# A change to a kernel

A Trainium2 kernel in Tile for eight cores. Each change is traced through the code before it is run; then its result is given, and at the end why.

## The inputs

From the reference program:

~~~python
kernel_name = 'mk_adaln_d1_jaxref_r4_a2eb44'
~~~

The reference program's inputs, by name, type and shape, before any split over the cores:

~~~text
L0_attn_x: bfloat16 [8, 1024, 256]
L0_attn_wq: bfloat16 [256, 256]
L0_attn_aq: bfloat16 [16, 256]
L0_attn_bq: bfloat16 [256, 16]
L0_attn_wk: bfloat16 [256, 256]
L0_attn_ak: bfloat16 [16, 256]
L0_attn_bk: bfloat16 [256, 16]
L0_attn_wv: bfloat16 [256, 256]
L0_attn_av: bfloat16 [16, 256]
L0_attn_bv: bfloat16 [256, 16]
L0_attn_wo: bfloat16 [256, 256]
L0_attn_ao: bfloat16 [16, 256]
L0_attn_bo: bfloat16 [256, 16]
L0_ffn_Wg: bfloat16 [4, 256]
L0_ffn_bg: bfloat16 [4]
L0_ffn_Wi: bfloat16 [1024, 256]
L0_ffn_Wo: bfloat16 [256, 1024]
L0_ffn_A: bfloat16 [4, 4, 256]
L0_ffn_B: bfloat16 [4, 1024, 4]
L0_c: bfloat16 [8, 256]
L0_wmod: bfloat16 [256, 1536]
~~~

## The kernel

This version passes the check below.

~~~python
import concourse.bass as bass
from concourse import mybir
BF = mybir.dt.bfloat16
F32 = mybir.dt.float32
ALU = mybir.AluOpType
AF = mybir.ActivationFunctionType
AX = mybir.AxisListType
PSUM = bass.MemoryType.PSUM
CW = 256
ORDER = (1, 0, 2, 3)
FIN = [(2, 3), (0, 1), (4, 5), (6,), (7,)]
SHIFT = 40.0
LAG = 2
def input_shard_spec():
    b = ("core_a", "core_b", "hbm")
    return {"L0_attn_x": (b, None, None), "L0_c": (b, None)}
def kernel(tc, ins, outs):
    nc = tc.nc
    out = outs[0]
    x = ins["L0_attn_x"]
    ctxs = []
    def pool(*a, **k):
        p = tc.tile_pool(*a, **k)
        ctxs.append(p)
        return p.__enter__()
    cst = pool(name="cst", bufs=1)
    big = pool(name="big", bufs=1)
    wk_ = pool(name="work", bufs=2)
    pp = pool(name="pp", bufs=20)
    ps_c = pool(name="ps_c", bufs=1, space=PSUM)
    ps_a = pool(name="ps_a", bufs=7, space=PSUM)
    pe_cols = [0]
    def width(o):
        n = 1
        for d in o.shape[1:]:
            n *= d
        return n
    def mm(o, **k):
        pe_cols[0] += width(o)
        return nc.tensor.matmul(o, **k)
    def tr(o, i, idn):
        pe_cols[0] += width(o)
        return nc.tensor.transpose(o, i, idn)
    xs = big.tile([128, 8, 256], BF, name="xs")
    def ldx(a, b):
        nc.sync.dma_start(out=xs[:, a:b, :], in_=x[:, a * 128:b * 128].rearrange("o (t p) d -> p (o t) d", p=128))
    c2 = cst.tile([2, 128], BF, name="c2")
    wmod = big.tile([128, 2, 1536], BF, name="wmod")
    wsrc = ins["L0_wmod"].rearrange("(k p) n -> p k n", p=128)
    wraw = {n: big.tile([128, 2, 256], BF, name="w" + n) for n in "qkvo"}
    Aall = cst.tile([128, 256], BF, name="Aall")
    Ball = cst.tile([128, 2, 4, 32], BF, name="Ball")
    warm = cst.tile([1, 8], F32, name="warm")
    ones = cst.tile([128, 512], BF, name="ones")
    ident = cst.tile([128, 128], BF, name="ident")
    zer = cst.tile([128, 240], BF, name="zer")
    nc.vector.memset(zer[:], 0.0)
    nc.vector.memset(Ball[:], 0.0)
    nc.vector.memset(warm[:], 0.0)
    nc.vector.memset(ones[:], 1.0)
    nc.vector.memset(Aall[:], 0.0)
    nc.gpsimd.affine_select(out=ident[:], in_=ones[:, 0:128], compare_op=ALU.is_equal, fill=0.0, base=0,
                            pattern=[[-1, 128]], channel_multiplier=1)
    def lda(n, eng):
        i = "qkvo".index(n)
        eng.dma_start(out=Aall[32 * i:32 * i + 16, :], in_=ins["L0_attn_a" + n][:, :])
    def ldb(n, eng):
        i = "qkvo".index(n)
        eng.dma_start(out=Ball[:, :, i, 0:16], in_=ins["L0_attn_b" + n].rearrange("(t p) r -> p t r", p=128))
    def ldw(n):
        nc.sync.dma_start(out=wraw[n][:], in_=ins["L0_attn_w" + n].rearrange("(t p) d -> p t d", p=128))
    ldx(2, 4)
    nc.sync.dma_start(out=c2[:], in_=ins["L0_c"].rearrange("o (k p) -> (o k) p", k=2))
    ldb("q", nc.scalar)
    ldb("k", nc.scalar)
    nc.scalar.activation(warm[:], warm[:], AF.Exp)
    ldb("v", nc.scalar)
    ldb("o", nc.scalar)
    nc.sync.dma_start(out=wmod[:, :, 0:512], in_=wsrc[:, :, 0:512])
    ldw("q")
    lda("q", nc.sync)
    ldw("k")
    lda("k", nc.sync)
    ldx(0, 2)
    ldw("v")
    lda("v", nc.sync)
    ldx(4, 8)
    lda("o", nc.sync)
    ldw("o")
    nc.sync.dma_start(out=wmod[:, :, 512:1536], in_=wsrc[:, :, 512:1536])
    WiS = big.tile([128, 8, 256], BF, name="WiS")
    nc.sync.dma_start(out=WiS[:], in_=ins["L0_ffn_Wi"].rearrange("(p j) d -> p j d", j=8))
    WoS = big.tile([128, 2, 1024], BF, name="WoS")
    nc.sync.dma_start(out=WoS[:], in_=ins["L0_ffn_Wo"].rearrange("(t p) f -> p t f", p=128))
    GA = cst.tile([128, 256], BF, name="GA")
    nc.gpsimd.memset(GA[:], 0.0)
    nc.sync.dma_start(out=GA[0:4, :], in_=ins["L0_ffn_Wg"][:, :])
    nc.sync.dma_start(out=GA[4:20, :], in_=ins["L0_ffn_A"].rearrange("e r d -> (e r) d"))
    Bf = cst.tile([128, 4, 8, 4], BF, name="Bf")
    nc.sync.dma_start(out=Bf[:], in_=ins["L0_ffn_B"].rearrange("e (p j) r -> p e j r", j=8))
    bgb = cst.tile([128, 4], BF, name="bgb")
    nc.sync.dma_start(out=bgb[:], in_=ins["L0_ffn_bg"][:].partition_broadcast(128))
    pj = cst.tile([128, 4], F32, name="pj")
    pmask = cst.tile([128, 2], F32, name="pmask")
    nc.gpsimd.memset(pj[:], 1.0)
    nc.gpsimd.affine_select(out=pj[:], in_=pj[:], pattern=[[-32, 4]], compare_op=ALU.is_ge, fill=0.0, base=0,
                            channel_multiplier=1)
    nc.gpsimd.affine_select(out=pj[:], in_=pj[:], pattern=[[32, 4]], compare_op=ALU.is_ge, fill=0.0, base=15,
                            channel_multiplier=-1)
    nc.vector.tensor_reduce(pmask[:, 0:1], pj[:], AX.X, ALU.add)
    nc.vector.tensor_scalar(pmask[:, 1:2], pmask[:, 0:1], -1.0, 1.0, ALU.mult, ALU.add)
    thr = cst.tile([128, 4, 4], F32, name="thr")
    nc.vector.memset(thr[:], 1.2e-38)
    for e in range(1, 4):
        nc.vector.memset(thr[:, e, 0:e], 0.0)
    mhalf = cst.tile([128, 2], F32, name="mhalf")
    nc.vector.memset(mhalf[:], -0.5)
    V = big.tile([128, 8, 16, 17], BF, name="V")
    lo_t = [cst.tile([128, len(f), 128], BF, name=f"lo{i}") for i, f in enumerate(FIN)]
    Bp2 = [cst.tile([128, 8, 128], BF, name=f"Bp2{i}") for i in range(2)]
    sT = cst.tile([128, 2, 2], BF, name="sT")
    def mk_silu():
        th = cst.tile([2, 128], F32, name="th")
        nc.scalar.activation(th[:], c2[:], AF.Tanh, scale=0.5)
        sl = cst.tile([2, 128], F32, name="sl")
        nc.vector.scalar_tensor_tensor(sl[:], th[:], 1.0, c2[:], ALU.add, ALU.mult)
        sl2 = cst.tile([2, 2, 128], BF, name="sl2")
        nc.vector.tensor_scalar(sl2[:, 0, :], sl[:], 0.5, None, ALU.mult)
        nc.vector.scalar_tensor_tensor(sl2[:, 1, :], sl[:], 0.5, sl2[:, 0, :], ALU.mult, ALU.subtract)
        sT_ps = ps_a.tile([128, 4], BF, name="sT_ps", tag="a")
        for hl in range(2):
            tr(sT_ps[:, 2 * hl:2 * hl + 2], sl2[:, hl, :], ident[0:2, 0:2])
        nc.vector.tensor_copy(sT[:], sT_ps[:].rearrange("p (a b) -> p a b", a=2))
    modc = cst.tile([128, 8], F32, name="modc")
    def mod_cols(first, col0):
        ps = ps_a.tile([128, 4], F32, name="modps", tag="a")
        for jj in range(2):
            for dt in range(2):
                for k in range(2):
                    for hl in range(2):
                        mm(ps[:, 2 * jj + dt:2 * jj + dt + 1],
                                         lhsT=wmod[:, k, (first + jj) * 256 + dt * 128:(first + jj) * 256 + dt * 128 + 128],
                                         rhs=sT[:, hl, k:k + 1], start=(k + hl == 0), stop=(k + hl == 2))
        nc.vector.tensor_copy(modc[:, col0:col0 + 2], ps[:, 0:2])
        nc.vector.tensor_scalar(modc[:, col0 + 2:col0 + 4], ps[:, 2:4], 1.0, None, ALU.add)
    hT = big.tile([128, 2, 1024], BF, name="hT")
    h2T = big.tile([128, 2, 1024], BF, name="h2T")
    x2 = big.tile([128, 8, 256], F32, name="x2")
    def ln_stats(src, ts):
        n = len(ts)
        mv = wk_.tile([128, 2, 2], F32, name="mv", bufs=4)
        for i, t in enumerate(ts):
            st = wk_.tile([128, 6], F32, name="st", bufs=4)
            nc.vector.bn_stats(st[:], src[:, t, :])
            nc.vector.bn_aggr(mv[:, i, :], st[:])
        ve = wk_.tile([128, 2], F32, name="ve", bufs=4)
        nc.gpsimd.tensor_scalar(ve[:, 0:n], mv[:, 0:n, 1], 1.0, 1e-5, ALU.mult, ALU.add)
        rs = wk_.tile([128, 2], F32, name="rs", bufs=4)
        nc.gpsimd.tensor_tensor(rs[:, 0:n], ve[:, 0:n], mhalf[:, 0:n], ALU.pow)
        return mv, rs
    def ln_norm(src, ts, mv, rs):
        xn = wk_.tile([128, 2, 256], BF, name="xn", bufs=4)
        for i, t in enumerate(ts):
            nc.vector.tensor_scalar(xn[:, i, :], src[:, t, :], mv[:, i, 0:1], rs[:, i:i + 1], ALU.subtract, ALU.mult)
        return xn
    def ln_tr(xn, ts, dst, mcol, act=False):
        n = len(ts)
        if act:
            pst = [ps_a.tile([128, 256], BF, name="lnps", tag="a") for _ in range(2)]
        else:
            ps = ps_a.tile([128, 2, 256], BF, name="lnps", tag="a")
            pst = [ps[:, dt] for dt in range(2)]
        for dt in range(2):
            for i in range(n):
                tr(pst[dt][:, i * 128:(i + 1) * 128], xn[:, i, dt * 128:(dt + 1) * 128], ident[:])
        for dt in range(2):
            sc, bi = modc[:, mcol + 2 + dt:mcol + 3 + dt], modc[:, mcol + dt:mcol + dt + 1]
            o = dst[:, dt, ts[0] * 128:(ts[-1] + 1) * 128]
            if act and dt == 1:
                nc.scalar.activation(o, pst[dt][:, 0:128 * n], AF.Identity, scale=sc, bias=bi)
            else:
                nc.vector.tensor_scalar(o, pst[dt][:, 0:128 * n], sc, bi, ALU.mult, ALU.add)
    Bt = cst.tile([128, 256], BF, name="Bt")
    WT = {}
    def mk_bt(lo, hi):
        bt_ps = ps_a.tile([128, 256], BF, name="bt_ps", tag="a")
        for ot in range(2):
            tr(bt_ps[lo:hi, ot * 128:(ot + 1) * 128],
                                Ball[:, ot, lo // 32:hi // 32].rearrange("p a b -> p (a b)"), ident[:])
        nc.scalar.mul(Bt[lo:hi], bt_ps[lo:hi], 1.0 / 16.0)
    def mkw(n):
        i = "qkvo".index(n)
        ps = ps_a.tile([128, 2, 256], F32, name="wps", tag="a")
        for dt in range(2):
            for ot in range(2):
                mm(ps[:, dt, ot * 128:(ot + 1) * 128], lhsT=wraw[n][:, ot, dt * 128:(dt + 1) * 128],
                                 rhs=ident[:], start=(dt + ot == 0), stop=False)
        for dt in range(2):
            mm(ps[:, dt, :], lhsT=Aall[32 * i:32 * i + 16, dt * 128:(dt + 1) * 128],
                             rhs=Bt[32 * i:32 * i + 16, :], start=False, stop=(dt == 1))
        WT[n] = big.tile([128, 2, 256], BF, name="WT" + n)
        return ps
    qT = big.tile([128, 2, 1024], BF, name="qT")
    kX = [big.tile([128, 2, 1024], BF, name=f"kX{i}") for i in range(2)]
    def proj(n, c, pro=False):
        sl_ = slice(c * CW, (c + 1) * CW)
        if n == "k" and pro:
            p = [ps_a.tile([128, 256], F32, name="kp", tag="a") for _ in range(2)]
            for mt in range(2):
                for k in range(2):
                    mm(p[mt][:], lhsT=WT[n][:, k, mt * 128:(mt + 1) * 128], rhs=hT[:, k, sl_], start=(k == 0), stop=(k == 1))
            for par in range(2):
                nc.vector.tensor_scalar(kX[par][:, 0, sl_], p[0][:], pmask[:, par:par + 1], None, ALU.mult)
                nc.scalar.activation(kX[par][:, 1, sl_], p[1][:], AF.Copy, scale=pmask[:, par:par + 1])
            return
        p = ps_a.tile([128, 2, 256], F32, name=n + "p", tag="a")
        for mt in range(2):
            for k in range(2):
                if n == "v":
                    mm(p[:, mt, :], lhsT=hT[:, k, c * CW + mt * 128:c * CW + (mt + 1) * 128],
                                     rhs=WT["v"][:, k, :], start=(k == 0), stop=(k == 1))
                else:
                    mm(p[:, mt, :], lhsT=WT[n][:, k, mt * 128:(mt + 1) * 128],
                                     rhs=hT[:, k, sl_], start=(k == 0), stop=(k == 1))
        if n == "q":
            if pro:
                nc.scalar.copy(qT[:, :, sl_], p[:])
            else:
                nc.vector.tensor_copy(qT[:, :, sl_], p[:])
        elif n == "k" and not pro:
            kf = wk_.tile([128, 2, 256], BF, name="kf")
            nc.vector.tensor_copy(kf[:], p[:])
            for par in range(2):
                nc.gpsimd.tensor_scalar(kX[par][:, :, sl_], kf[:], pmask[:, par:par + 1], None, ALU.mult)
        else:
            nc.vector.tensor_copy(V[:, 2 * c:2 * c + 2, :, 0:16], p[:].rearrange("p t (h d) -> p t h d", d=16))
    def g_proj(c):
        ts = (2 * c, 2 * c + 1)
        mv, rs = ln_stats(xs, ts)
        yield
        yield
        xn = ln_norm(xs, ts, mv, rs)
        yield
        ln_tr(xn, ts, hT, 0)
        yield
        proj("k", c)
        yield
        proj("q", c)
        yield
        proj("v", c)
        yield
    quads = []
    for c in ORDER:
        for t in (2 * c, 2 * c + 1):
            order = [t] + list(range(t))
            for n, kb in enumerate(order):
                quads.append((t, kb, n == 0, n == len(order) - 1))
    Sx, Px, cns, cxs = {}, {}, {}, [None]
    def q_scores(u):
        t, kb, first, last = quads[u]
        Sx[u] = [ps_a.tile([128, 2, 2, 128], F32, name="S", tag="a") for _ in range(4)]
        for mt in range(2):
            for par in range(2):
                for j in range(4):
                    r = slice(32 * j, 32 * j + 32)
                    nc.tensor.matmul(Sx[u][j][:, mt, par, :], lhsT=kX[par][r, mt, kb * 128:(kb + 1) * 128],
                                     rhs=qT[r, mt, t * 128:(t + 1) * 128], start=True, stop=True)
    def q_exp(u):
        t, kb, first, last = quads[u]
        S = Sx.pop(u)
        Px[u] = []
        for j in range(4):
            P = pp.tile([128, 4, 128], BF, name="P")
            Px[u].append(P)
            nc.scalar.activation(P[:], S[j][:].rearrange("p m r q -> p (m r) q"), AF.Exp, scale=0.25, bias=-SHIFT)
            if kb == t:
                nc.gpsimd.affine_select(out=P[:], in_=P[:], pattern=[[0, 4], [1, 128]],
                                        compare_op=ALU.is_ge, fill=0.0, base=0, channel_multiplier=-1)
    def q_pv(u):
        t, kb, first, last = quads[u]
        Ps = Px.pop(u)
        if first:
            cxs[0] = ps_c.tile([128, 512], F32, name="cx")
        cx = cxs[0][:, 0:272].rearrange("p (j m r e) -> p j m r e", j=4, m=2, r=2)
        for j in range(4):
            for m in range(2):
                for par in range(2):
                    i = 2 * m + par
                    nc.tensor.matmul(cx[:, j, m, par, :], lhsT=Ps[j][:, i, :], rhs=V[:, kb, 8 * m + 2 * j + par, :],
                                     start=(first and j + i == 0), stop=(last and j + i == 6), skip_group_check=True)
        if last:
            rc = wk_.tile([128, 4, 2, 2], F32, name="rc")
            nc.vector.reciprocal(rc[:], cx[:, :, :, :, 16])
            cn = cns[t] = wk_.tile([128, 2, 4, 2, 16], BF, name="cn", bufs=4)
            for m in range(2):
                nc.vector.tensor_tensor(cn[:, m], cx[:, :, m, :, 0:16],
                                        rc[:, :, m].unsqueeze(3).to_broadcast([128, 4, 2, 16]), ALU.mult)
            for i, f in enumerate(FIN):
                if f[-1] == t:
                    gens.append(g_finish(i))
    gsb = cst.tile([128, 2, 256], F32, name="gsb")
    WiT = big.tile([128, 2, 8, 128], BF, name="WiT")
    WoT = big.tile([128, 8, 256], BF, name="WoT")
    GAT = cst.tile([128, 2, 20], BF, name="GAT")
    BT = [big.tile([128, 8, 128], BF, name=f"BT{i}") for i in range(2)]
    flock = []
    half = [0]
    done = set()
    def g_prep():
        mod_cols(3, 4)
        srep = cst.tile([128, 2, 2, 128], BF, name="srep")
        nc.gpsimd.tensor_copy(srep[:], sT[:].unsqueeze(3).to_broadcast([128, 2, 2, 128]))
        yield
        yield
        graw = cst.tile([128, 512], F32, name="graw")
        for i, j in enumerate((2, 5)):
            gp = ps_a.tile([128, 256], F32, name="gp", tag="a")
            for k in range(2):
                for hl in range(2):
                    mm(gp[:], lhsT=srep[:, hl, k, :], rhs=wmod[:, k, j * 256:(j + 1) * 256],
                       start=(k + hl == 0), stop=(k + hl == 2))
            nc.vector.tensor_copy(graw[:, i * 256:(i + 1) * 256], gp[:])
            yield
        gm = cst.tile([128, 512], F32, name="gm")
        sg = cst.tile([128, 512], F32, name="sg")
        nc.vector.tensor_scalar(sg[:], graw[:], 0.0, 2.0, ALU.is_ge, ALU.mult)
        nc.vector.scalar_tensor_tensor(gm[:], graw[:], -1.0, graw[:], ALU.mult, ALU.max)
        nc.vector.tensor_scalar(gm[:], gm[:], 0.25, None, ALU.max)
        nc.vector.scalar_tensor_tensor(gsb[:].rearrange("p a b -> p (a b)"), sg[:], -1.0, gm[:], ALU.add, ALU.mult)
        yield
        ps = mkw("o")
        nc.vector.tensor_tensor(WT["o"][:], ps[:], gsb[:, 0:1, :].to_broadcast([128, 2, 256]), ALU.mult)
        done.add("out")
        yield
        for k in range(2):
            ps = ps_a.tile([128, 8, 128], BF, name="wips", tag="a")
            for j in range(8):
                tr(ps[:, j, :], WiS[:, j, k * 128:(k + 1) * 128], ident[:])
            nc.vector.tensor_copy(WiT[:, k], ps[:])
            yield
        ps = ps_a.tile([128, 2, 128], BF, name="gaps", tag="a")
        for k in range(2):
            tr(ps[:, k, :], GA[:, k * 128:(k + 1) * 128], ident[:])
        nc.vector.tensor_copy(GAT[:], ps[:, :, 0:20])
        Bs = Bf[:].rearrange("p e j r -> p j e r")
        v4 = lambda i, o0: Bp2[i][:, :, o0:o0 + 16].rearrange("p j (e r) -> p j e r", r=4)
        nc.gpsimd.tensor_copy(v4(0, 0), Bs)
        nc.gpsimd.tensor_copy(v4(1, 16), Bs)
        nc.gpsimd.tensor_scalar(v4(1, 0), Bs, -1.0, None, ALU.mult)
        yield
        for jh in range(2):
            ps = ps_a.tile([128, 4, 256], BF, name="wops", tag="a")
            for j in range(4):
                for t in range(2):
                    src = WoS[:, t, :].rearrange("p (q j) -> p j q", j=8)[:, jh * 4 + j, :]
                    tr(ps[:, j, t * 128:(t + 1) * 128], src, ident[:])
            nc.vector.tensor_tensor(WoT[:, jh * 4:(jh + 1) * 4, :], ps[:], gsb[:, 1:2, :].to_broadcast([128, 4, 256]), ALU.mult)
            yield
        for i in range(2):
            ps = ps_a.tile([128, 8, 128], BF, name="btps", tag="a")
            for j in range(8):
                tr(ps[:, j, :], Bp2[i][:, j, :], ident[:])
            nc.vector.tensor_copy(BT[i][:], ps[:])
            yield
        done.add("ffn")
    every = [big.tile([128, 8, 256 * len(f)], BF, name=f"ev{i}") for i, f in enumerate(FIN)]
    obs = [big.tile([128, len(f), 256], BF, name=f"ob{i}") for i, f in enumerate(FIN)]
    def dummy(n, w=512):
        d = ps_a.tile([128, 512], F32, name="warmup", tag="a")
        for _ in range(n):
            mm(d[:, 0:w], lhsT=ones[:, 0:128], rhs=ones[:, 0:w], start=True, stop=True)
    def g_finish(fi):
        ts = FIN[fi]
        n = len(ts)
        W = 128 * n
        tsl = slice(ts[0], ts[-1] + 1)
        hs = slice(ts[0] * 128, (ts[-1] + 1) * 128)
        tail = fi == len(FIN) - 1
        yield
        if not tail:
            yield
        while "out" not in done:
            yield
        cT = wk_.tile([128, 2, 256], BF, name="cT")
        ps2 = ps_a.tile([128, 2, 2, 128], BF, name="cps2", tag="a")
        for i, t in enumerate(ts):
            for k in range(2):
                tr(ps2[:, k, i, :], cns[t][:, k].rearrange("p j r d -> p (j r d)"), ident[:])
        nc.vector.tensor_copy(cT[:, :, 0:W], ps2[:, :, 0:n].rearrange("p k t q -> p k (t q)"))
        if tail:
            dummy(2)
        yield
        op = ps_a.tile([128, 2, 256], F32, name="op", tag="a")
        for i in range(n):
            for k in range(2):
                mm(op[:, i, :], lhsT=cT[:, k, i * 128:(i + 1) * 128], rhs=WT["o"][:, k, :],
                                 start=(k == 0), stop=(k == 1))
        nc.vector.tensor_tensor(x2[:, tsl, :], op[:, 0:n], xs[:, tsl, :], ALU.add)
        if tail:
            dummy(12)
        yield
        mv, rs = ln_stats(x2, ts)
        yield
        if not tail:
            yield
        xn = ln_norm(x2, ts, mv, rs)
        yield
        ln_tr(xn, ts, h2T, 4, act=tail)
        yield
        while "ffn" not in done:
            yield
        rp = ps_a.tile([128, 2, 20], F32, name="rp", tag="a")
        for i, t in enumerate(ts):
            for k in range(2):
                mm(rp[:, i, :], lhsT=h2T[:, k, t * 128:(t + 1) * 128], rhs=GAT[:, k, :],
                                 start=(k == 0), stop=(k == 1))
        nf = 512 // W
        def f_base(ps, b):
            for f in range(nf):
                for k in range(2):
                    mm(ps[:, f, :], lhsT=WiT[:, k, nf * b + f, :], rhs=h2T[:, k, hs],
                                     start=(f + k == 0), stop=False)
        def f_lora(ps, b, s):
            for f in range(nf):
                mm(ps[:, f, :], lhsT=BT[s][:, nf * b + f, :], rhs=lT[:, 0:W], start=False,
                                 stop=(f == nf - 1), skip_group_check=(s == 1))
        if tail:
            St = [ps_a.tile([128, nf, W], F32, name="Sf", tag="a") for _ in range(2)]
            for b in range(2):
                f_base(St[b], b)
            dummy(4)
        sh = [128, n, 4]
        R = wk_.tile([128, 2, 20], F32, name="R", bufs=3)
        L = wk_.tile([128, 2, 4], F32, name="L")
        nc.vector.tensor_tensor(L[:, 0:n], rp[:, 0:n, 0:4], bgb[:].unsqueeze(1).to_broadcast(sh), ALU.add)
        nc.vector.tensor_copy(R[:, 0:n, 4:20], rp[:, 0:n, 4:20])
        Ln = L[:, 0:n]
        D = wk_.tile([128, 2, 4, 4], F32, name="D")
        nc.vector.tensor_tensor(D[:, 0:n], Ln.unsqueeze(2).to_broadcast([128, n, 4, 4]),
                                Ln.unsqueeze(3).to_broadcast([128, n, 4, 4]), ALU.subtract)
        m1 = wk_.tile([128, 2], F32, name="m1")
        nc.vector.tensor_reduce(m1[:, 0:n], Ln, AX.X, ALU.max)
        nc.vector.tensor_tensor(D[:, 0:n], D[:, 0:n], thr[:].unsqueeze(1).to_broadcast([128, n, 4, 4]), ALU.is_ge)
        d = wk_.tile([128, 2, 4], F32, name="d")
        nc.vector.tensor_tensor(d[:, 0:n], Ln, m1[:, 0:n].unsqueeze(2).to_broadcast(sh), ALU.subtract)
        rank = wk_.tile([128, 2, 4], F32, name="rank")
        nc.vector.tensor_reduce(rank[:, 0:n], D[:, 0:n], AX.X, ALU.add)
        ex = wk_.tile([128, 2, 2, 4], F32, name="ex")
        if tail:
            nc.scalar.activation(ex[:, 0, 0:n], d[:, 0:n], AF.Exp)
        lo = lo_t[fi]
        rk4 = rank[:, 0:n].unsqueeze(3).to_broadcast([128, n, 4, 4])
        low = R[:, 0:n, 4:20].rearrange("p t (e r) -> p t e r", r=4)
        for s in range(2):
            nc.vector.scalar_tensor_tensor(lo[:, :, 16 * s:16 * s + 16].rearrange("p t (e r) -> p t e r", r=4), rk4, float(s),
                                           low, ALU.is_equal, ALU.mult)
        yield
        if not tail:
            yield
            nc.scalar.activation(ex[:, 0, 0:n], d[:, 0:n], AF.Exp)
        lps = ps_a.tile([128, 2, 128], BF, name="lps", tag="a")
        for i in range(n):
            tr(lps[:, i, :], lo[:, i, :], ident[:])
        lT = wk_.tile([128, 256], BF, name="lT")
        nc.vector.tensor_copy(lT[:, 0:W], lps[:, 0:n].rearrange("p t q -> p (t q)"))
        nc.vector.scalar_tensor_tensor(ex[:, 1, 0:n], rank[:, 0:n], 1.0, ex[:, 0, 0:n], ALU.is_equal, ALU.mult)
        zr = wk_.tile([128, 2, 2], F32, name="zr", bufs=3)
        nc.vector.tensor_reduce(zr[:, :, 0:n], ex[:, :, 0:n], AX.X, ALU.add)
        w = wk_.tile([128, 2, 2], F32, name="w", bufs=3)
        nc.vector.reciprocal(w[:, 0, 0:n], zr[:, 0, 0:n])
        if tail:
            nc.vector.tensor_tensor(w[:, 1, 0:n], w[:, 0, 0:n], zr[:, 1, 0:n], ALU.mult)
        else:
            rrep = wk_.tile([128, 2, 128], BF, name="rrep")
            for i in range(n):
                nc.vector.tensor_scalar(rrep[:, i, :], ones[:, 0:128], zr[:, 1, i:i + 1], None, ALU.mult)
            yield
            rb_ps = ps_a.tile([128, 256], F32, name="rb_ps", tag="a")
            for i in range(n):
                mm(rb_ps[:, i * 128:(i + 1) * 128], lhsT=rrep[:, i, :], rhs=ident[:], start=True, stop=True)
            rb = wk_.tile([128, 256], BF, name="rb")
            nc.vector.tensor_copy(rb[:, 0:W], rb_ps[:, 0:W])
            rbb = rb[:, 0:W].unsqueeze(1).to_broadcast([128, nf, W])
        rr = [wk_.tile([128, 8, W], BF, name=f"rr{s}{n}") for s in range(2)]
        if not tail:
            yield
            while flock:
                yield
            flock.append(fi)
            for b in range(8 // nf):
                while half[0]:
                    yield
                ps = ps_a.tile([128, nf, W], F32, name="fps", tag="a")
                js = slice(nf * b, nf * b + nf)
                f_base(ps, b)
                f_lora(ps, b, 0)
                nc.vector.tensor_scalar(rr[0][:, js, :], ps[:], 0.0, None, ALU.max)
                yield
                f_lora(ps, b, 1)
                nc.vector.scalar_tensor_tensor(rr[1][:, js, :], ps[:], 0.0, rbb, ALU.max, ALU.mult)
                nc.gpsimd.tensor_tensor(rr[0][:, js, :], rr[0][:, js, :], rr[1][:, js, :], ALU.add)
                yield
            yield
            po = ps_a.tile([128, 2, 256], F32, name="po", tag="a")
            for i in range(n):
                for jh in range(2):
                    for j in range(4 * jh, 4 * jh + 4):
                        mm(po[:, i, :], lhsT=rr[0][:, j, i * 128:(i + 1) * 128], rhs=WoT[:, j, :],
                                         start=(j == 0), stop=(j == 7))
                    yield
            for i in range(n):
                nc.vector.scalar_tensor_tensor(obs[fi][:, i, :], po[:, i, :], w[:, 0, i:i + 1], x2[:, ts[i], :], ALU.mult, ALU.add)
            flock.pop()
        else:
            for s in range(2):
                for b in range(2):
                    f_lora(St[b], b, s)
                    o = rr[s][:, nf * b:nf * b + nf, :]
                    if (s + b) % 2 == 0:
                        nc.scalar.activation(o, St[b][:], AF.Relu)
                    else:
                        nc.vector.tensor_scalar(o, St[b][:], 0.0, None, ALU.max)
            for i in range(n):
                pos = []
                for s in range(2):
                    po = ps_a.tile([128, 256], F32, name="po", tag="a")
                    pos.append(po)
                    for j in range(8):
                        mm(po[:], lhsT=rr[s][:, j, i * 128:(i + 1) * 128], rhs=WoT[:, j, :],
                                         start=(j == 0), stop=(j == 7))
                tm = wk_.tile([128, 256], F32, name="tm")
                nc.vector.scalar_tensor_tensor(tm[:], pos[0][:], w[:, 0, i:i + 1], x2[:, ts[i], :], ALU.mult, ALU.add)
                nc.vector.scalar_tensor_tensor(obs[fi][:, i, :], pos[1][:], w[:, 1, i:i + 1], tm[:], ALU.mult, ALU.add)
        cc.remote_dma_broadcast_einops(every[fi][:], obs[fi][:].rearrange("p t d -> p (t d)"), remote_sem=cc.sems[fi],
                                       repeat="R p f -> S p R f")
    E = mybir.EngineType
    with tc.collective(replica_groups=[list(range(8))], shared_outs=[e[:] for e in every], sems=len(FIN)) as cc:
        with tc.manual_schedule(engines={E.PE, E.Activation, E.DVE, E.Pool}):
            gens = []
            c0, c1 = ORDER[0], ORDER[1]
            t0, t1 = (2 * c0, 2 * c0 + 1), (2 * c1, 2 * c1 + 1)
            dummy(9)
            st0 = ln_stats(xs, t0)
            mk_silu()
            mk_bt(0, 64)
            xn0 = ln_norm(xs, t0, *st0)
            mod_cols(0, 0)
            dummy(2)
            psq = mkw("q")
            nc.scalar.copy(WT["q"][:], psq[:])
            st1 = ln_stats(xs, t1)
            psk = mkw("k")
            nc.vector.tensor_copy(WT["k"][:], psk[:])
            dummy(2)
            ln_tr(xn0, t0, hT, 0, act=True)
            mk_bt(64, 128)
            dummy(3)
            proj("q", c0, pro=True)
            proj("k", c0, pro=True)
            xn1 = ln_norm(xs, t1, *st1)
            psv = mkw("v")
            nc.vector.tensor_copy(WT["v"][:], psv[:])
            ln_tr(xn1, t1, hT, 0)
            dummy(2)
            q_scores(0)
            q_exp(0)
            proj("k", c1, pro=True)
            dummy(2)
            proj("v", c0)
            q_scores(1)
            q_exp(1)
            nc.gpsimd.memset(V[:, :, :, 16:17], 1.0)
            proj("v", c1)
            dummy(2)
            q_scores(2)
            for i in range(2):
                nc.gpsimd.memset(Bp2[i][:], 0.0)
            for i in range(len(FIN)):
                nc.gpsimd.memset(lo_t[i][:], 0.0)
            def phase():
                for e in list(gens):
                    try:
                        next(e)
                    except StopIteration:
                        gens.remove(e)
            def g_q(c):
                proj("q", c)
                yield
            pjg = {c: g_proj(c) for c in ORDER[2:]}
            pjg[c1] = g_q(c1)
            gens += [pjg[c1], pjg[ORDER[2]], g_prep()]
            PAD = 1900
            for u in range(2, len(quads) + LAG):
                pe_cols[0] = 0
                if u < len(quads):
                    q_exp(u)
                phase()
                if u + 1 < len(quads):
                    cn_ = quads[u + 1][0] // 2
                    if cn_ in pjg:
                        e = pjg.pop(cn_)
                        if e in gens:
                            for _ in e:
                                pass
                            gens.remove(e)
                        if cn_ == ORDER[2]:
                            gens.append(pjg[ORDER[3]])
                    q_scores(u + 1)
                q_pv(u - LAG)
                half[0] = 1
                phase()
                half[0] = 0
                while u < len(quads) and pe_cols[0] < PAD and not quads[u - LAG][3]:
                    mm(cxs[0][:, 272:512], lhsT=ones[:, 0:128], rhs=zer[:], start=False, stop=False, skip_group_check=True)
            while gens:
                phase()
        for i, f in enumerate(FIN):
            cc.wait_inc(cc.sems[i], 16, acquire=[every[i][:]])
            for k, t in enumerate(f):
                nc.sync.dma_start(out=out[:, t * 128:(t + 1) * 128, :].rearrange("r p d -> p r d"),
                                  in_=every[i][:, :, k * 256:(k + 1) * 256])
    for p in reversed(ctxs):
        p.__exit__(None, None, None)
~~~

## The check

Each version is built for the chip and then run in the instruction-level simulator with its race detector on. The run must end, and the outputs must be finite and agree with the reference within bounds. A version can fail by a data race, a semaphore race, a deadlock, NaN or inf, wrong values, a read of memory that it has not written, or a refusal by the build. The simulator fills memory that was never written with NaN and refuses most reads of bytes that still belong to an earlier tile. Tile gives a tile its slot at its first write; tiles of one tag take their slots in the order in which the code first writes them, while other ready work may be reordered; a deadlock over slots is found when the kernel is built. The race detector takes semaphore waits and drains, with what follows from them, as order. Queue order serves between TensorE's matmuls and transposes, except in the row-tile case below; on another engine it does not order a compute instruction's write after an earlier compute instruction's read, whatever the distance. It also counts as data races, when nothing orders them, two engines on one PSUM bank and 32-partition quadrant, reads included; two matmuls from different row tiles of one tiling mode into one bank and quadrant; and two Pool instructions in which different Q7 cores both read or both write the same 16 partitions, the cores being counted from each operand's start partition. A wait on an engine's compute instruction covers its earlier compute instructions. Most reads of SBUF or PSUM bytes last written under another tensor's name are refused, padding included.

## Change 1, to the kernel above

~~~diff
--- before.py
+++ after.py
@@ -7,9 +7,11 @@
 AX = mybir.AxisListType
 PSUM = bass.MemoryType.PSUM
 CW = 256
-ORDER = (1, 0, 2, 3)
-FIN = [(2, 3), (0, 1), (4, 5), (6,), (7,)]
-SHIFT = 40.0
+ORDER = (1, 2, 0, 3)
+FIN = [(2, 3), (4, 5), (0, 1), (6,), (7,)]
+SHIFT = 24.0
+HIGH = 100.0
+LOW = 46.0
 LAG = 2
 def input_shard_spec():
     b = ("core_a", "core_b", "hbm")
@@ -109,13 +111,35 @@
                             channel_multiplier=-1)
     nc.vector.tensor_reduce(pmask[:, 0:1], pj[:], AX.X, ALU.add)
     nc.vector.tensor_scalar(pmask[:, 1:2], pmask[:, 0:1], -1.0, 1.0, ALU.mult, ALU.add)
+    inj = cst.tile([128, 2], F32, name="inj")
+    ij = cst.tile([128, 2, 4], F32, name="ij")
+    nc.gpsimd.memset(ij[:], 1.0)
+    nc.gpsimd.affine_select(out=ij[:], in_=ij[:], pattern=[[16, 2], [-32, 4]], compare_op=ALU.is_equal, fill=0.0, base=-16,
+                            channel_multiplier=1)
+    nc.vector.tensor_reduce(inj[:], ij[:], AX.X, ALU.add)
+    injq = cst.tile([128, 2], F32, name="injq")
+    nc.vector.tensor_scalar(injq[:], inj[:], -4.0 * SHIFT, None, ALU.mult)
+    notinj = cst.tile([128, 2], F32, name="notinj")
+    nc.vector.tensor_scalar(notinj[:], inj[:], -1.0, 1.0, ALU.mult, ALU.add)
+    bo = cst.tile([128, 2, 16], BF, name="bo")
+    nc.gpsimd.memset(bo[:], 1.0)
+    nc.gpsimd.affine_select(out=bo[:], in_=bo[:], pattern=[[128, 2], [-16, 16]], compare_op=ALU.is_ge, fill=0.0, base=0,
+                            channel_multiplier=1)
+    nc.gpsimd.affine_select(out=bo[:], in_=bo[:], pattern=[[-128, 2], [16, 16]], compare_op=ALU.is_ge, fill=0.0, base=15,
+                            channel_multiplier=-1)
+    neg = cst.tile([128, 128], BF, name="neg")
+    nc.gpsimd.memset(neg[:], -1e30)
+    nc.gpsimd.affine_select(out=neg[:], in_=neg[:], pattern=[[1, 128]], compare_op=ALU.is_ge, fill=0.0, base=-1,
+                            channel_multiplier=-1)
+    mn = cst.tile([128, 2, 2, 128], BF, name="mn")
+    nc.gpsimd.memset(mn[:], 0.0)
     thr = cst.tile([128, 4, 4], F32, name="thr")
     nc.vector.memset(thr[:], 1.2e-38)
     for e in range(1, 4):
         nc.vector.memset(thr[:, e, 0:e], 0.0)
     mhalf = cst.tile([128, 2], F32, name="mhalf")
     nc.vector.memset(mhalf[:], -0.5)
-    V = big.tile([128, 8, 16, 17], BF, name="V")
+    Vc = [big.tile([128, 2, 16, 17], BF, name=f"V{c}") for c in range(4)]
     lo_t = [cst.tile([128, len(f), 128], BF, name=f"lo{i}") for i, f in enumerate(FIN)]
     Bp2 = [cst.tile([128, 8, 128], BF, name=f"Bp2{i}") for i in range(2)]
     sT = cst.tile([128, 2, 2], BF, name="sT")
@@ -200,40 +224,95 @@
                              rhs=Bt[32 * i:32 * i + 16, :], start=False, stop=(dt == 1))
         WT[n] = big.tile([128, 2, 256], BF, name="WT" + n)
         return ps
-    qT = big.tile([128, 2, 1024], BF, name="qT")
-    kX = [big.tile([128, 2, 1024], BF, name=f"kX{i}") for i in range(2)]
-    def proj(n, c, pro=False):
-        sl_ = slice(c * CW, (c + 1) * CW)
-        if n == "k" and pro:
-            p = [ps_a.tile([128, 256], F32, name="kp", tag="a") for _ in range(2)]
-            for mt in range(2):
-                for k in range(2):
-                    mm(p[mt][:], lhsT=WT[n][:, k, mt * 128:(mt + 1) * 128], rhs=hT[:, k, sl_], start=(k == 0), stop=(k == 1))
-            for par in range(2):
-                nc.vector.tensor_scalar(kX[par][:, 0, sl_], p[0][:], pmask[:, par:par + 1], None, ALU.mult)
-                nc.scalar.activation(kX[par][:, 1, sl_], p[1][:], AF.Copy, scale=pmask[:, par:par + 1])
-            return
+    kX01 = [big.tile([128, 2, 512], BF, name=f"kX01{i}") for i in range(2)]
+    kXc = {c: [big.tile([128, 2, 256], BF, name=f"kX{c}{i}") for i in range(2)] for c in (2, 3)}
+    qXc = [[big.tile([128, 2, 256], BF, name=f"qX{c}{i}") for i in range(2)] for c in range(4)]
+    def kx(par, kb):
+        if kb < 4:
+            return kX01[par][:, :, kb * 128:(kb + 1) * 128]
+        return kXc[kb // 2][par][:, :, (kb % 2) * 128:(kb % 2 + 1) * 128]
+    def qx(par, t):
+        return qXc[t // 2][par][:, :, (t % 2) * 128:(t % 2 + 1) * 128]
+    def proj_mm(p, n, mt, cols):
+        for k in range(2):
+            mm(p, lhsT=WT[n][:, k, mt * 128:(mt + 1) * 128], rhs=hT[:, k, cols], start=(k == 0), stop=(k == 1))
+    def proj_v(c, act=False):
+        p = ps_a.tile([128, 2, 256], F32, name="vp", tag="a")
+        for mt in range(2):
+            for k in range(2):
+                mm(p[:, mt, :], lhsT=hT[:, k, c * CW + mt * 128:c * CW + (mt + 1) * 128],
+                   rhs=WT["v"][:, k, :], start=(k == 0), stop=(k == 1))
+        o, i = Vc[c][:, :, :, 0:16], p[:].rearrange("p t (h d) -> p t h d", d=16)
+        if act:
+            nc.scalar.copy(o, i)
+        else:
+            nc.vector.tensor_copy(o, i)
+    def split(dst, src, ic):
+        for par in range(2):
+            nc.vector.tensor_scalar(dst[par][:], src[:], pmask[:, par:par + 1], ic[:, par:par + 1], ALU.mult, ALU.add)
+    def proj_f(n, c):
         p = ps_a.tile([128, 2, 256], F32, name=n + "p", tag="a")
         for mt in range(2):
-            for k in range(2):
-                if n == "v":
-                    mm(p[:, mt, :], lhsT=hT[:, k, c * CW + mt * 128:c * CW + (mt + 1) * 128],
-                                     rhs=WT["v"][:, k, :], start=(k == 0), stop=(k == 1))
-                else:
-                    mm(p[:, mt, :], lhsT=WT[n][:, k, mt * 128:(mt + 1) * 128],
-                                     rhs=hT[:, k, sl_], start=(k == 0), stop=(k == 1))
-        if n == "q":
-            if pro:
-                nc.scalar.copy(qT[:, :, sl_], p[:])
-            else:
-                nc.vector.tensor_copy(qT[:, :, sl_], p[:])
-        elif n == "k" and not pro:
-            kf = wk_.tile([128, 2, 256], BF, name="kf")
-            nc.vector.tensor_copy(kf[:], p[:])
-            for par in range(2):
-                nc.gpsimd.tensor_scalar(kX[par][:, :, sl_], kf[:], pmask[:, par:par + 1], None, ALU.mult)
-        else:
-            nc.vector.tensor_copy(V[:, 2 * c:2 * c + 2, :, 0:16], p[:].rearrange("p t (h d) -> p t h d", d=16))
+            proj_mm(p[:, mt, :], n, mt, slice(c * CW, (c + 1) * CW))
+        f = wk_.tile([128, 2, 256], BF, name=n + "f")
+        nc.vector.tensor_copy(f[:], p[:])
+        return f
+    def g_exact(t, banks=None):
+        mx = wk_.tile([128, 4, 4], F32, name="mx")
+        for kb in [t] + list(range(t)):
+            for jp in (0, 2):
+                ps = banks[:2] if banks else [ps_a.tile([128, 4, 128], F32, name="Sn", tag="a") for _ in range(2)]
+                if kb == t:
+                    for p in ps:
+                        mm(p[:], lhsT=ident[:], rhs=neg[:].unsqueeze(1).to_broadcast([128, 4, 128]), start=True, stop=False,
+                           skip_group_check=True)
+                for mt in range(2):
+                    for par in range(2):
+                        for j in (jp, jp + 1):
+                            r = slice(32 * j, 32 * j + 32)
+                            nc.tensor.matmul(ps[j - jp][:, 2 * mt + par, :], lhsT=qx(par, t)[r, mt, :],
+                                             rhs=kx(par, kb)[r, mt, :], start=(kb != t), stop=True, skip_group_check=True)
+                for j in (jp, jp + 1):
+                    if kb == t:
+                        nc.vector.tensor_reduce(mx[:, j, :], ps[j - jp][:], AX.X, ALU.max)
+                    else:
+                        m2 = wk_.tile([128, 4], F32, name="m2")
+                        nc.vector.tensor_reduce(m2[:], ps[j - jp][:], AX.X, ALU.max)
+                        nc.vector.tensor_tensor(mx[:, j, :], mx[:, j, :], m2[:], ALU.max)
+                yield
+        for par in range(2):
+            o = mn[:, par].rearrange("p m (j r) -> p m j r", r=32)[:, :, :, 16 * (1 - par)]
+            nc.vector.tensor_scalar(o, mx[:].rearrange("p j (m r) -> p m j r", r=2)[:, :, :, par], 4.0 * SHIFT, -1.0,
+                                    ALU.add, ALU.mult)
+        yield
+        ps = banks[2] if banks else ps_a.tile([128, 2, 2, 128], BF, name="mnT", tag="a")
+        for par in range(2):
+            for mt in range(2):
+                tr(ps[:, par, mt, :], mn[:, par, mt, :], ident[:])
+        for par in range(2):
+            nc.vector.scalar_tensor_tensor(qx(par, t), qx(par, t), notinj[:, par:par + 1], ps[:, par], ALU.mult, ALU.add)
+        yield
+    kmx = cst.tile([16, 1], F32, name="kmx")
+    kbs = cst.tile([16, 1], F32, name="kbs")
+    flg = {c: cst.tile([1, 1], mybir.dt.int32, name=f"flg{c}") for c in (1, 2, 3)}
+    def flag(c, qm):
+        kc = wk_.tile([16, 1], F32, name="kc")
+        nc.vector.scalar_tensor_tensor(kc[:], kmx[:], 1.0 / (16.0 * HIGH * HIGH), kbs[:], ALU.mult, ALU.max)
+        vi = wk_.tile([16, 1], BF, name="vi")
+        nc.vector.tensor_scalar(vi[:], qm, kc[:], 1.0, ALU.mult, ALU.is_ge)
+        return vi
+    def flag_mm(c, vi):
+        ps = ps_a.tile([1, 1], F32, name="vps", tag="a")
+        mm(ps[:], lhsT=vi[:], rhs=ones[0:16, 0:1], start=True, stop=True)
+        nc.vector.tensor_copy(flg[c][:], ps[:])
+    def guard(c):
+        rv = nc.values_load(flg[c][0:1, 0:1], min_val=0, max_val=16)
+        banks = [ps_a.tile([128, 4, 128], F32, name="Sn", tag="a") for _ in range(2)]
+        banks.append(ps_a.tile([128, 2, 2, 128], BF, name="mnT", tag="a"))
+        with tc.If(rv > 0):
+            for t in (2 * c, 2 * c + 1):
+                for _ in g_exact(t, banks):
+                    pass
     def g_proj(c):
         ts = (2 * c, 2 * c + 1)
         mv, rs = ln_stats(xs, ts)
@@ -243,11 +322,31 @@
         yield
         ln_tr(xn, ts, hT, 0)
         yield
-        proj("k", c)
-        yield
-        proj("q", c)
-        yield
-        proj("v", c)
+        kf = proj_f("k", c)
+        sk = wk_.tile([128, 2, 256], BF, name="sk")
+        nc.gpsimd.tensor_tensor(sk[:], kf[:], kf[:], ALU.mult)
+        yield
+        split(kXc[c], kf, inj)
+        qf = proj_f("q", c)
+        sq = wk_.tile([128, 2, 256], BF, name="sq")
+        nc.gpsimd.tensor_tensor(sq[:], qf[:], qf[:], ALU.mult)
+        yield
+        split(qXc[c], qf, injq)
+        proj_v(c)
+        yield
+        yield
+        ps = ps_a.tile([16, 2, 256], F32, name="nps", tag="a")
+        for i, f in enumerate((sk, sq)):
+            for mt in range(2):
+                mm(ps[:, i, :], lhsT=bo[:, mt, :], rhs=f[:, mt, :], start=(mt == 0), stop=(mt == 1))
+        nm = wk_.tile([16, 2], F32, name="nm")
+        nc.vector.tensor_reduce(nm[:], ps[:], AX.X, ALU.max)
+        nc.vector.tensor_tensor(kmx[:], kmx[:], nm[:, 0:1], ALU.max)
+        vi = flag(c, nm[:, 1:2])
+        yield
+        yield
+        flag_mm(c, vi)
+        yield
         yield
     quads = []
     for c in ORDER:
@@ -259,12 +358,13 @@
     def q_scores(u):
         t, kb, first, last = quads[u]
         Sx[u] = [ps_a.tile([128, 2, 2, 128], F32, name="S", tag="a") for _ in range(4)]
-        for mt in range(2):
-            for par in range(2):
-                for j in range(4):
-                    r = slice(32 * j, 32 * j + 32)
-                    nc.tensor.matmul(Sx[u][j][:, mt, par, :], lhsT=kX[par][r, mt, kb * 128:(kb + 1) * 128],
-                                     rhs=qT[r, mt, t * 128:(t + 1) * 128], start=True, stop=True)
+        for jp in (0, 2):
+            for mt in range(2):
+                for par in range(2):
+                    for j in (jp, jp + 1):
+                        r = slice(32 * j, 32 * j + 32)
+                        nc.tensor.matmul(Sx[u][j][:, mt, par, :], lhsT=kx(par, kb)[r, mt, :],
+                                         rhs=qx(par, t)[r, mt, :], start=True, stop=True)
     def q_exp(u):
         t, kb, first, last = quads[u]
         S = Sx.pop(u)
@@ -272,7 +372,7 @@
         for j in range(4):
             P = pp.tile([128, 4, 128], BF, name="P")
             Px[u].append(P)
-            nc.scalar.activation(P[:], S[j][:].rearrange("p m r q -> p (m r) q"), AF.Exp, scale=0.25, bias=-SHIFT)
+            nc.scalar.activation(P[:], S[j][:].rearrange("p m r q -> p (m r) q"), AF.Exp, scale=0.25)
             if kb == t:
                 nc.gpsimd.affine_select(out=P[:], in_=P[:], pattern=[[0, 4], [1, 128]],
                                         compare_op=ALU.is_ge, fill=0.0, base=0, channel_multiplier=-1)
@@ -286,7 +386,7 @@
             for m in range(2):
                 for par in range(2):
                     i = 2 * m + par
-                    nc.tensor.matmul(cx[:, j, m, par, :], lhsT=Ps[j][:, i, :], rhs=V[:, kb, 8 * m + 2 * j + par, :],
+                    nc.tensor.matmul(cx[:, j, m, par, :], lhsT=Ps[j][:, i, :], rhs=Vc[kb // 2][:, kb % 2, 8 * m + 2 * j + par, :],
                                      start=(first and j + i == 0), stop=(last and j + i == 6), skip_group_check=True)
         if last:
             rc = wk_.tile([128, 4, 2, 2], F32, name="rc")
@@ -537,8 +637,7 @@
     with tc.collective(replica_groups=[list(range(8))], shared_outs=[e[:] for e in every], sems=len(FIN)) as cc:
         with tc.manual_schedule(engines={E.PE, E.Activation, E.DVE, E.Pool}):
             gens = []
-            c0, c1 = ORDER[0], ORDER[1]
-            t0, t1 = (2 * c0, 2 * c0 + 1), (2 * c1, 2 * c1 + 1)
+            t0, t1 = (2, 3), (0, 1)
             dummy(9)
             st0 = ln_stats(xs, t0)
             mk_silu()
@@ -552,25 +651,81 @@
             psk = mkw("k")
             nc.vector.tensor_copy(WT["k"][:], psk[:])
             dummy(2)
-            ln_tr(xn0, t0, hT, 0, act=True)
+            xn1 = ln_norm(xs, t1, *st1)
+            pst = [ps_a.tile([128, 512], BF, name="lnps", tag="a") for _ in range(2)]
+            for ts, xn in ((t0, xn0), (t1, xn1)):
+                for dt in range(2):
+                    for i, t in enumerate(ts):
+                        tr(pst[dt][:, t * 128:(t + 1) * 128], xn[:, i, dt * 128:(dt + 1) * 128], ident[:])
+            nc.vector.tensor_scalar(hT[:, 0, 0:512], pst[0][:], modc[:, 2:3], modc[:, 0:1], ALU.mult, ALU.add)
+            nc.scalar.activation(hT[:, 1, 0:512], pst[1][:], AF.Identity, scale=modc[:, 3:4], bias=modc[:, 1:2])
             mk_bt(64, 128)
-            dummy(3)
-            proj("q", c0, pro=True)
-            proj("k", c0, pro=True)
-            xn1 = ln_norm(xs, t1, *st1)
+            hs_ps = ps_a.tile([128, 2], F32, name="hs_ps", tag="a")
+            for dt in range(2):
+                for i in range(2):
+                    mm(hs_ps[:, dt:dt + 1], lhsT=xn1[:, i, dt * 128:(dt + 1) * 128], rhs=ones[:, 0:1], start=(i == 0), stop=(i == 1))
+            dummy(2)
+            kp = [ps_a.tile([128, 512], F32, name="kp", tag="a") for _ in range(2)]
+            for mt in range(2):
+                proj_mm(kp[mt][:], "k", mt, slice(0, 512))
+            qp = [ps_a.tile([128, 256], F32, name="qp", tag="a") for _ in range(2)]
+            for mt in range(2):
+                proj_mm(qp[mt][:], "q", mt, slice(256, 512))
+            sk0 = cst.tile([128, 2, 512], BF, name="sk0")
+            sq0 = cst.tile([128, 2, 256], BF, name="sq0")
+            hb = cst.tile([128, 2], F32, name="hb")
+            nc.vector.scalar_tensor_tensor(hb[:], hs_ps[:], 1.0 / 256.0, modc[:, 2:4], ALU.mult, ALU.mult)
+            hbb = cst.tile([128, 2], BF, name="hbb")
+            nc.vector.tensor_tensor(hbb[:], hb[:], modc[:, 0:2], ALU.add)
+            for d, s_ in ((sk0, kp), (sq0, qp)):
+                for mt in (1, 0):
+                    nc.scalar.activation(d[:, mt, :], s_[mt][:], AF.Square)
+            kb_ps = ps_a.tile([128, 2], F32, name="kb_ps", tag="a")
+            for mt in range(2):
+                for k in range(2):
+                    mm(kb_ps[:, mt:mt + 1], lhsT=WT["k"][:, k, mt * 128:(mt + 1) * 128], rhs=hbb[:, k:k + 1],
+                       start=(k == 0), stop=(k == 1))
+            skb = cst.tile([128, 2], BF, name="skb")
+            nc.scalar.activation(skb[:], kb_ps[:], AF.Square)
+            nps = ps_a.tile([16, 512], F32, name="nps", tag="a")
+            for mt in range(2):
+                mm(nps[:], lhsT=bo[:, mt, :], rhs=sk0[:, mt, :], start=(mt == 0), stop=(mt == 1))
+            npq = ps_a.tile([16, 257], F32, name="npq", tag="a")
+            for mt in range(2):
+                mm(npq[:, 0:256], lhsT=bo[:, mt, :], rhs=sq0[:, mt, :], start=(mt == 0), stop=(mt == 1))
+            for mt in range(2):
+                mm(npq[:, 256:257], lhsT=bo[:, mt, :], rhs=skb[:, mt:mt + 1], start=(mt == 0), stop=(mt == 1))
+            for par in range(2):
+                nc.scalar.activation(kX01[par][:, 1, :], kp[1][:], AF.Identity, scale=pmask[:, par:par + 1],
+                                     bias=inj[:, par:par + 1])
+            nc.vector.tensor_reduce(kmx[:], nps[:], AX.X, ALU.max)
+            qm = cst.tile([16, 1], F32, name="qm")
+            nc.vector.tensor_reduce(qm[:], npq[:, 0:256], AX.X, ALU.max)
+            nc.vector.tensor_scalar(kbs[:], npq[:, 256:257], 1.0 / (16.0 * LOW * LOW), None, ALU.mult)
+            vi = flag(1, qm[:])
+            for par in range(2):
+                nc.vector.tensor_scalar(kX01[par][:, 0, :], kp[0][:], pmask[:, par:par + 1], inj[:, par:par + 1],
+                                        ALU.mult, ALU.add)
+                nc.scalar.activation(qXc[1][par][:, 1, :], qp[1][:], AF.Identity, scale=pmask[:, par:par + 1],
+                                     bias=injq[:, par:par + 1])
+                if par == 0:
+                    flag_mm(1, vi)
+            for par in range(2):
+                nc.vector.tensor_scalar(qXc[1][par][:, 0, :], qp[0][:], pmask[:, par:par + 1], injq[:, par:par + 1],
+                                        ALU.mult, ALU.add)
             psv = mkw("v")
-            nc.vector.tensor_copy(WT["v"][:], psv[:])
-            ln_tr(xn1, t1, hT, 0)
+            nc.scalar.copy(WT["v"][:], psv[:])
             dummy(2)
+            guard(1)
             q_scores(0)
             q_exp(0)
-            proj("k", c1, pro=True)
+            proj_v(1)
             dummy(2)
-            proj("v", c0)
             q_scores(1)
             q_exp(1)
-            nc.gpsimd.memset(V[:, :, :, 16:17], 1.0)
-            proj("v", c1)
+            proj_v(0)
+            for c in range(4):
+                nc.gpsimd.memset(Vc[c][:, :, :, 16:17], 1.0)
             dummy(2)
             q_scores(2)
             for i in range(2):
@@ -583,28 +738,33 @@
                         next(e)
                     except StopIteration:
                         gens.remove(e)
-            def g_q(c):
-                proj("q", c)
+            def g_zero():
+                qf = proj_f("q", 0)
                 yield
-            pjg = {c: g_proj(c) for c in ORDER[2:]}
-            pjg[c1] = g_q(c1)
-            gens += [pjg[c1], pjg[ORDER[2]], g_prep()]
+                yield
+                split(qXc[0], qf, injq)
+                for t in (0, 1):
+                    yield from g_exact(t)
+            pjg = {2: g_proj(2), 0: g_zero(), 3: g_proj(3)}
+            gens += [pjg[2], g_prep()]
+            first_q = {c: min(i for i, q in enumerate(quads) if q[0] // 2 == c) for c in ORDER}
             PAD = 1900
             for u in range(2, len(quads) + LAG):
                 pe_cols[0] = 0
                 if u < len(quads):
                     q_exp(u)
                 phase()
+                for c in ORDER[1:]:
+                    if u + 2 == first_q[c]:
+                        for _ in pjg[c]:
+                            pass
+                        if pjg[c] in gens:
+                            gens.remove(pjg[c])
+                        if c == 2:
+                            gens += [pjg[0], pjg[3]]
+                    if u + 1 == first_q[c] and c != 0:
+                        guard(c)
                 if u + 1 < len(quads):
-                    cn_ = quads[u + 1][0] // 2
-                    if cn_ in pjg:
-                        e = pjg.pop(cn_)
-                        if e in gens:
-                            for _ in e:
-                                pass
-                            gens.remove(e)
-                        if cn_ == ORDER[2]:
-                            gens.append(pjg[ORDER[3]])
                     q_scores(u + 1)
                 q_pv(u - LAG)
                 half[0] = 1
~~~

### Trace

1. The diff, hunk by hunk.
- Constants: `ORDER` becomes (1,2,0,3), `FIN` is reordered, `SHIFT` is 24, and `HIGH`/`LOW` are new.
- New cst tiles `inj`, `ij`, `injq`, `notinj`, `bo`, `neg`, `mn`; `V` becomes four `Vc`.
- `qT`/`kX` become `kX01`, `kXc`, `qXc`; `proj` is split up; `g_exact`, `flag`, `flag_mm`, `guard` are new, on tag "a" and work tags `mx`, `m2`, `kc`, `vi`.
- `g_proj` gains squares, `nps` and a flag.
- `q_scores` loops by `jp`; `q_exp` loses its bias; `q_pv` reads `Vc`.
- The prologue is rewritten; the main loop gets `g_zero`, drains and guards.

2. Constants by hand. `ij` keeps 1 where p = 32j+16-16·par: row 16 of each block for par 0, row 0 for par 1. `pmask` column 0 covers rows 0..15 of a block and column 1 covers 16..31, so the injected row lies in the half that is zeroed. K gets 1 there and Q gets `-4.0 * SHIFT` = -96, exact in bf16. A score becomes qk-96, and 0.25 of it is qk/4-24. The lost activation bias is thereby replaced.

3. `bo` keeps 128m+p-16h in 0..15, so h = 8m + p//16, the head numbering that `q_pv` uses (`8 * m + 2 * j + par`). `neg` keeps -1e30 where i-p-1 >= 0, a key after the query. In `g_exact` the output rows are queries (`lhsT=qx`, `rhs=kx`), so the orientation fits.

4. `g_exact` accumulation. For kb == t the mask matmul covers all 512 columns with `start=True`, and the four 128-column matmuls use `start=False`: bits set, so they add. For other kb each has `start=True` and clears the whole bank's bits, but nothing accumulates afterwards; the Trainium skill's PSUM page states that only bits are cleared and data stay. Each `mx[:, j]` is written at kb = t, which comes first, for j = 0,1 and then 2,3, before any max reads it.

5. Can two row tiles meet in one bank? With `banks`, ps[0] takes row tile 0 at jp=0 and row tile 2 at jp=2. Between them `tensor_reduce` reads that bank on DVE; the next PE write must wait for that read, and that read for the earlier matmuls. The order goes through semaphores, not the PE queue. The mask matmul uses all 128 rows, another tiling mode than the 32-row ones, so the row-tile clause of the check does not name that pair. In `q_scores` each j has its own S tile, so each bank sees one row tile.

6. Maximum back into Q. `o` is (mx+96)·(-1) = -max(qk), placed at column 32j+16(1-par), matching `inj`. The transpose puts it on that partition; `qx*notinj + ps` replaces -96. Its operands are one SBUF tensor, one PSUM tensor and an fp32 [P,1] scalar, which is legal. `mn` is zeroed by Pool beforehand, so the transposes read no unwritten bytes. Later t values overwrite the same columns only.

7. The bound in `flag`. It fires when |q|²·|k|² reaches (4·100)² or |q|²·|kbar|² reaches (4·46)². Otherwise exponents stay below 76, and at least one visible key has an exponent no lower than about -70, because kbar averages tokens 0..255, visible to chunks 1, 2 and 3. Both are inside fp32 and bf16 range. `hb` is hs/256 times scale, plus shift, which matches h. Chunk 0 has no such mean and always takes `g_exact`. A masked score in an exact diagonal block could exceed the causal maximum, even to inf in P; where P is finite, `affine_select` fills those positions with 0 before `q_pv`. That remains a small concern.

8. First writers. `kmx` and `kbs` are written in the prologue before `flag(1)`. Chunk 2's generator updates `kmx` before chunk 3's. `flg[c]` is written by `flag_mm` before `guard(c)`. `Vc[1]` and `Vc[0]` come from `proj_v`, column 16 from the memsets, all before `q_pv(0)` at u=2.

9. Prologue slots of the 7 on tag "a". `lnps` 2 are released by the two hT writes. `hs_ps` 1, dummy 1, `kp` 2, `qp` 2 make 6. `hb` then frees `hs_ps`. `kb_ps`, `nps`, `npq` on top of the four live ones make 7, and `skb` frees `kb_ps`. `vps` is written after the DVE reads that free `nps` and `npq`. No cycle follows. `npq` is 257·4 = 1028 bytes and its two groups close one after the other. kp[0] is read by ACT and then DVE; Tile serializes two engines on a bank within a tensor.

10. Main loop. Quads: chunk 1 has 7, chunk 2 starts at 7 (11 quads), chunk 0 at 18 (3), chunk 3 at 21 (15), total 36. `pjg[2]` is drained at u=5 and `guard(2)` emitted at u=6, right before `q_scores(7)`. `pjg[0]` is drained at u=16 before `q_scores(18)` at u=17. `pjg[3]` is drained by u=19, with `guard(3)` at u=20. Each Q rewrite precedes its readers.

11. Slots at a guard: `q_exp(u)` is already emitted, so the S readers precede it. A `g_finish` may hold one `fps` across the half phase; three guard banks plus that fit, and they free before the next four S tiles. The added branch is a scheduling unit with `fps`, `cx` and P live across it; all their slots are already held.

12. Finish order. Finishes are appended at u = 8, 19, 22, 29, 37. `cn` has 4 slots: t=0 (u=20) takes t=2's, read soon after u=8; t=6 (u=29) takes t=4's, read about u=21. `lT`, with 2 slots: the tail's write needs fi=2's FFN reads, which fall near u=36..38, while the tail reaches `lT` about eight phases after u=37. `rr02` serves fi=0,1,2 with 2 slots, and fi=0 is long done. No slot cycle appears.

13. Space: Q adds 4 KiB, squares and `kf`/`qf` about 9 KiB, `mn` and the rest about 2 KiB. The large terms (`every` 32, `pp` 20, `rr` 24, `x2` 8 and the 4 KiB tiles) leave room under 208 KiB. New Pool instructions all start at partition 0, so the core mapping is uniform.

14. Weighing. No step reaches a certain fault. The riskiest new access is the reuse of guard banks between row tiles 0 and 2 inside `tc.If`; the DVE reduce of `ps[j - jp]` closes it. What remains open is how the builder takes `values_load` and a branch within the manual schedule, with tiles first written inside; the printed lines show no refusal. The forecast is a pass.

Verdict before the run: it passes the check (chance of passing: 71 in 100).

### Result

The version passed the check.

## Why change 1 passed

A near version deadlocked:

~~~text
concourse.bass_interp.DeadlockException: Deadlock detected!
Tile Sn_2563 (needed by I-2561, BassTileConditionalBlock from kernel.py::310) is waiting for a slot of tag 'a' of pool 'ps_a' (bufs=7); only 1 of that tag's slots is held (by po_2530), but this control-flow block can't start until as many are free as its body uses.
If the tiles on a line above must be live at the same time, raise bufs= for their tag or give some of them another tag.
Core 0, ins I-3058, InstMatmult from kernel.py::364 deadlocked waiting for instruction I-2790, InstTensorScalarPtr from kernel.py::293 to complete in instruction I-3058
[cut]
~~~

From that version to this one:

~~~diff
--- before.py
+++ after.py
@@ -258,9 +258,9 @@
         nc.vector.tensor_copy(f[:], p[:])
         return f
-    def g_exact(t):
+    def g_exact(t, banks=None):
         mx = wk_.tile([128, 4, 4], F32, name="mx")
         for kb in [t] + list(range(t)):
             for jp in (0, 2):
-                ps = [ps_a.tile([128, 4, 128], F32, name="Sn", tag="a") for _ in range(2)]
+                ps = banks[:2] if banks else [ps_a.tile([128, 4, 128], F32, name="Sn", tag="a") for _ in range(2)]
                 if kb == t:
                     for p in ps:
@@ -286,5 +286,5 @@
                                     ALU.add, ALU.mult)
         yield
-        ps = ps_a.tile([128, 2, 2, 128], BF, name="mnT", tag="a")
+        ps = banks[2] if banks else ps_a.tile([128, 2, 2, 128], BF, name="mnT", tag="a")
         for par in range(2):
             for mt in range(2):
@@ -308,7 +308,9 @@
     def guard(c):
         rv = nc.values_load(flg[c][0:1, 0:1], min_val=0, max_val=16)
+        banks = [ps_a.tile([128, 4, 128], F32, name="Sn", tag="a") for _ in range(2)]
+        banks.append(ps_a.tile([128, 2, 2, 128], BF, name="mnT", tag="a"))
         with tc.If(rv > 0):
             for t in (2 * c, 2 * c + 1):
-                for _ in g_exact(t):
+                for _ in g_exact(t, banks):
                     pass
     def g_proj(c):
~~~

The riskiest place is the slot demand of the `tc.If` in `guard`, because all PSUM work except `cx` shares tag "a" with seven slots. The message gives the rule: a control-flow block cannot start until as many slots are free as its body uses.

In the near version, `g_exact` made new `Sn` tiles on every trip. For `guard(3)` that is 28 + 1 for t = 6 and 32 + 1 for t = 7, or 62 tiles. The message reports one slot held, by `po_2530`, so six free were not enough. Likely the need is capped at all seven.

`po` spans the `yield` after each `jh`, and its reader comes after them, so it can be live when a guard is issued. In the queued order that reader likely follows the block, while the block waits for the slot. The score matmul waiting on an instruction in the block fits this, though the message does not name `po`'s reader.

In the passing version, two `Sn` tiles and one `mnT` are created once in `guard`, and `banks[:2] if banks else` reuses them for both t. The body needs three slots; with `po` that is four of seven. `g_zero` still calls `g_exact(t)` without banks, but outside any `tc.If`, so its tiles rotate one by one.

On a chip. No chip run of this version is shown, and a pass in the simulator leaves that open.

The trace in hindsight. The forecast was right. Step 11 decided it: "three guard banks plus that fit", since three plus one held slot is within seven. It named `fps` as a possible holder. The near run shows `po` in that role, and the sum is the same. The step did not state the block-start rule, nor that fresh tiles per trip would break it. Step 14 left open "tiles first written inside"; the pass settles that this build accepts the branch with three such tiles on tag "a"; whether an arm was executed is not shown. The pass also shows that no inf or NaN reached an output in this run, the concern of step 7; other inputs are not run. Two details of the trace are off, without changing an outcome. Step 11 says flatly that `fps` is live across the branch, but the message lists `po_2530` as the only holder of tag "a" there. Step 12 dates the `lT` reads of fi = 2 too late: counted by the yields, its `f_lora` calls fall in u = 33..36, which leaves the tail more room.

To carry over. When a Tile conditional is added to a kernel with a crowded PSUM tag, count the tiles its body uses over all unrolled trips against the slots free at its start, including tiles held across it by interleaved generators.
